# A change to a kernel

A Trainium2 kernel in raw Bass. Each change is traced through the code before it is run; then its result is given, and at the end why.

## The inputs

From the reference program:

~~~python
kernel_name = 'mk_flamingo_gated_d4_seqx_r4_5fc337'
~~~

The reference program's inputs, by name, type and shape:

~~~text
x: float32 [4, 512, 512]
ctx_512: float32 [4, 512, 128]
g_xattn: float32 [4]
g_ffn: float32 [4]
L0_xattn_W_k: float32 [128, 128]
L0_xattn_b_k: float32 [128]
L0_xattn_ln_gamma: float32 [512]
L0_xattn_ln_beta: float32 [512]
L0_ffn_W_syn: float32 [2048, 512]
L0_ffn_b_syn: float32 [2048]
L0_ffn_W_out: float32 [512, 2048]
L0_ffn_b_out: float32 [512]
L0_ffn_gamma: float32 [512]
L0_ffn_beta: float32 [512]
L1_xattn_Wq: float32 [128, 128]
L1_xattn_Wk: float32 [128, 128]
L1_xattn_gamma_raw: float32 []
L1_ffn_weight: float32 [512, 512]
L1_ffn_scale_weight: float32 [512]
L1_ffn_bias: float32 [512]
L2_xattn_Wq: float32 [2048, 512]
L2_xattn_w_kc_q: float32 [16, 128, 384]
L2_xattn_w_kc_kv: float32 [16, 128, 128]
L2_xattn_W_qr: float32 [16, 384, 64]
L2_xattn_W_kr: float32 [16, 128, 64]
L2_xattn_Wo: float32 [512, 2048]
L2_ffn_select_weight: float32 [8, 512, 8]
L2_ffn_select_mean_diff: float32 [8, 512]
L2_ffn_imp_center: float32 [8]
L2_ffn_imp_slope: float32 [8]
L2_ffn_lora_update: float32 [8, 512, 8]
L2_ffn_lora_degen: float32 [8, 512, 8]
L2_ffn_bias_w: float32 [8, 512]
L2_ffn_debias_w: float32 [8, 512]
L3_xattn_Wq: float32 [512, 512]
L3_xattn_Wkv_expand: float32 [1024, 128]
L3_xattn_Wout: float32 [512, 512]
L3_ffn_gate_w: float32 [2, 512]
L3_ffn_w_gate: float32 [2, 2048, 512]
L3_ffn_w_up: float32 [2, 2048, 512]
L3_ffn_w_down: float32 [2, 512, 2048]
~~~

## The kernel

This version passes the check below. Parts that the changes do not touch are left out, as marked.

~~~python
import math
from contextlib import ExitStack
import numpy as np
import concourse.bass as bass
from concourse import mybir
F32 = mybir.dt.float32
F32R = mybir.dt.float32r
ALU = mybir.AluOpType
ACT = mybir.ActivationFunctionType
AX = mybir.AxisListType
P = 128
B, S, D, DC = 4, 512, 512, 128
TILES = B * S // P
TB = S // P
C = D // P
HID = 2048
HC = HID // P
A_WORDS = 3 * B * S + 3 * DC + 1 + 11 * S + 16
BANK = 512
LN_EPS = 1e-5
class InOrder:
    def __init__(self, eng, sem):
        self.eng, self.sem, self.base, self.n = eng, sem, 0, 0
    def __call__(self, instruction):
        self.n += 1
        instruction.then_inc(self.sem, 1)
        self.eng.wait_ge(self.sem, self.base + self.n)
    def later(self, instruction):
        self.n += 1
        instruction.then_inc(self.sem, 1)
    def enter(self, i, per):
        outer = (self.base, self.n)
        self.base, self.n = self.base + self.n + i * per, 0
        return outer
    def leave(self, outer, turns, per):
        assert self.n == per, f"{self.sem}: {self.n} steps a turn, not {per}"
        self.base, self.n = outer[0], outer[1] + turns * per
def program(nc, inp, out, stages=8):
    ctx = ExitStack()
    with ctx:
        sems = {}
        def sem(name):
            if name not in sems:
                sems[name] = ctx.enter_context(nc.semaphore(name))
            return sems[name]
        def sb(name, shape, dt=F32, where=ctx):
            return where.enter_context(nc.sbuf_tensor(name, shape, dt))
        ps = ctx.enter_context(nc.psum_tensor("ps", [P, 8, BANK], F32))
        X = sb("X", [P, TILES, D])
        tg = sb("tg", [P, 8])
        ident = sb("ident", [P, P])
        ones = sb("ones", [P, P])
        minus_half = sb("minus_half", [P, TB])
        xn = sb("xn", [P, TB, D])
        xT_hi = sb("xT_hi", [P, C, S], F32R)
        xT_lo = sb("xT_lo", [P, C, S], F32R)
        ln_stats = sb("ln_stats", [P, TB, 6])
        ln_mv = sb("ln_mv", [P, TB, 2])
        ln_var = sb("ln_var", [P, TB])
        ln_rstd = sb("ln_rstd", [P, TB])
        abs_sums = sb("abs_sums", [P, 2 * B])
        def mm3(pe, o, l_hi, l_lo, r_hi, r_lo, start, stop):
            pe.matmul(o, l_hi, r_hi, start=start, stop=False)
            pe.matmul(o, l_hi, r_lo, start=False, stop=False)
            return pe.matmul(o, l_lo, r_hi, start=False, stop=stop)
        def plain(eng):
            eng.sem_inc(sem("plain"), 1)
        def end_stage(eng, n):
            eng.drain().then_inc(sem("stage_done"), 1)
            eng.wait_ge(sem("stage_done"), 4 * (n + 1))
        def ln_turn(s, i):
            return B * "abcdefgh".index(s) + i
        def norm_vector(dve, k, s, i, X=X):
            for j in range(TB):
                k(dve.bn_stats(ln_stats[:, j, :], X[:, i * TB + j, :]))
            for j in range(TB):
                plain(dve)
                k(dve.bn_aggr(ln_mv[:, j, :], ln_stats[:, j, :]))
            dve.tensor_scalar(ln_var[:, :], ln_mv[:, :, 1], LN_EPS, None, ALU.add).then_inc(sem("ln_var"), 1)
            dve.wait_ge(sem("ln_rstd"), ln_turn(s, i) + 1)
            for j in range(TB):
                dve.tensor_scalar(xn[:, j, :], X[:, i * TB + j, :], ln_mv[:, j, 0:1], ln_rstd[:, j:j + 1],
                                  ALU.subtract, ALU.mult).then_inc(sem("ln_xn"), 1)
            dve.wait_ge(sem("ln_xn"), TB * (ln_turn(s, i) + 1))
            for j in range(TB):
                dve.wait_ge(sem("ln_xT_hi"), TB * ln_turn(s, i) + j + 1)
                q = slice(j * P, (j + 1) * P)
                dve.tensor_tensor(xT_lo[:, :, q], ps[:, j % 2, :].rearrange("p (c t) -> p c t", c=C),
                                  xT_hi[:, :, q].bitcast(F32), ALU.subtract).then_inc(sem("ln_xT"), 1)
            dve.wait_ge(sem("ln_xT"), TB * (ln_turn(s, i) + 1))
        def norm_pool(pool, s, i):
            pool.wait_ge(sem("ln_var"), ln_turn(s, i) + 1)
            pool.tensor_tensor(ln_rstd[:, :], ln_var[:, :], minus_half[:, :], ALU.pow).then_inc(sem("ln_rstd"), 1)
        def norm_tensor(pe, s, i):
            for j in range(TB):
                pe.wait_ge(sem("ln_xn"), TB * ln_turn(s, i) + j + 1)
                if j >= 2:
                    pe.wait_ge(sem("ln_xT"), TB * ln_turn(s, i) + j - 1)
                for c in range(C):
                    t = pe.transpose(ps[:, j % 2, c * P:(c + 1) * P], xn[:, j, c * P:(c + 1) * P], ident[:, :])
                t.then_inc(sem("ln_xT_ps"), 1)
            pe.wait_ge(sem("ln_xT"), TB * (ln_turn(s, i) + 1))
        def norm_scalar(act, s, i):
            for j in range(TB):
                act.wait_ge(sem("ln_xT_ps"), TB * ln_turn(s, i) + j + 1)
                act.activation(xT_hi[:, :, j * P:(j + 1) * P], ps[:, j % 2, :].rearrange("p (c t) -> p c t", c=C),
                               ACT.Copy).then_inc(sem("ln_xT_hi"), 1)
        def search_turn(s, i):
            return (B * "bc".index(s) + i) * (ROUNDS + 1)
        def search_round(s, i):
            return (B * "bc".index(s) + i) * ROUNDS
        def search_vector(dve, k, i, data, junk, low, step, other, cand, cnt, take, kth):
            mine, theirs = slice(0, 2), slice(2, 4)
            for v in (low, step, cand):
                k.later(dve.tensor_scalar(v[:, theirs], v[:, theirs], -1.0, None, ALU.mult))
            dve.wait_ge(k.sem, k.base + k.n)
            dve.sem_inc(sem("search_set"), 1)
            plain(dve)
            with dve.Fori(0, ROUNDS // 2) as r:
                outer = k.enter(r, 2 * SEARCH_STEPS)
                for now, then in ((step, other), (other, step)):
                    k.later(dve.tensor_scalar(then[:, mine], now[:, mine], 0.5, None, ALU.mult))
                    for j in (0, 1):
                        k(dve.tensor_scalar(junk, data[:, j, :], cand[:, j:j + 1], 0.0, ALU.is_ge, ALU.add, accum_out=cnt[:, j:j + 1]))
                    k(dve.scalar_tensor_tensor(take[:, mine], cnt[:, mine], float(kth), now[:, mine], ALU.is_ge, ALU.mult))
                    k(dve.tensor_tensor(low[:, mine], low[:, mine], take[:, mine], ALU.add))
                    k(dve.tensor_tensor(cand[:, mine], low[:, mine], then[:, mine], ALU.add))
                k.leave(outer, ROUNDS // 2, 2 * SEARCH_STEPS)
        def search_vector_end(dve, k, s, i, low):
            dve.wait_ge(sem("search_try"), search_turn(s, i + 1))
            k(dve.tensor_scalar(low[:, 2:4], low[:, 2:4], -1.0, None, ALU.mult))
        def search_pool(pool, k, s, i, low, step, cand, cnt, take, kth, n):
            theirs = slice(2, 4)
# ... lines 134 to 136 left out
            with pool.Fori(0, ROUNDS) as r:
# ... lines 138 to 140 left out
                plain(pool)
                k(pool.tensor_scalar(take, cnt, float(2 * kth - n), None, ALU.is_ge))
                k(pool.tensor_tensor(take, take, step, ALU.mult))
                k.later(pool.tensor_tensor(low, low, take, ALU.add))
                k(pool.tensor_scalar(step, step, 0.5, None, ALU.mult))
                pool.tensor_tensor(cand, low, step, ALU.add).then_inc(sem("search_try"), 1)
                k.leave(outer, ROUNDS, 4)
        def search_scalar(act, s, i, data, junk, cand, cnt):
            with act.Fori(0, ROUNDS) as r:
                act.wait_ge(sem("search_try"), search_turn(s, i) + r + 1)
                t = search_round(s, i) + r
                for j in (2, 3):
                    act.activation(junk, data[:, j, :], ACT.Sign, bias=cand[:, j:j + 1], accum_out=cnt[:, j:j + 1])\
                        .then_inc(sem("search_count"), 1)
                    act.wait_ge(sem("search_count"), 2 * t + j - 1)
        stack = {}
        def mem(stage):
            stack[stage] = ExitStack()
            return lambda name, shape, dt=F32: sb(name, shape, dt, stack[stage])
        m = mem("A")
        a_ctxT = m("a_ctxT", [P, B * S])
# ... lines 162 to 172 left out
        a_st = m("a_st", [P, 16])
        m("a_pad", [P, C * HID + 2 * HID - A_WORDS])
        b_raw_syn, b_raw_out = m("b_raw_syn", [P, C * HID]), m("b_raw_out", [P, C * HID])
        stack["A"].close()
        m = mem("B")
        b_tsyn = m("b_tsyn", [P, C, HID], F32R)
        b_junk = m("b_junk", [P, 2, HID], mybir.dt.bfloat16)
        b_bsyn = m("b_bsyn", [P, HID])
        b_tout = m("b_tout", [P, HC, D], F32R)
        b_z = m("b_z", [P, TB, HID])
        b_y = m("b_y", [P, D])
        b_hT_hi, b_hT_lo = m("b_hT_hi", [P, HC, P], F32R), m("b_hT_lo", [P, HC, P], F32R)
        b_rows = m("b_rows", [P, 3, D])
        b_st = m("b_st", [P, 16])
        b_tk = m("b_tk", [P, 8, TB])
        stack["B"].close()
        b_weights = [w[:, :, :].rearrange("p a n -> p (a n)") for w in (b_tsyn, b_tout)]
        b_raw = [w[:, :] for w in (b_raw_syn, b_raw_out)]
        b_hT = [(b_hT_hi, b_hT_lo), tuple(w[:, :, :].rearrange("p c (a t) -> p (c a) t", t=P) for w in (xT_hi, xT_lo))]
        b_tmp = b_junk[:, :, :].rearrange("p a n -> p (a n)")
# ... lines 193 to 229 left out
        e_qkw_kept = nc.dram_tensor("e_qkw_kept", (E_HEADS // 2, P, 2, E_QKW), F32, kind="Internal").ap()
        e_g_kept = nc.dram_tensor("e_g_kept", (E_HEADS // 2, P, 2, 2 * D), F32, kind="Internal").ap()
# ... lines 232 to 279 left out
        def _(sp):
# ... lines 281 to 291 left out
            if stages > 1:
                for dst, src in zip(b_raw, (inp["wsynT"], inp["woutT"])):
                    sp.dma_start(dst, src).then_inc(sem("b_in"), 16)
            if stages > 1:
                sp.wait_ge(sem("stage_done"), 4)
# ... lines 297 to 338 left out
            if stages > 6:
# ... lines 340 to 344 left out
                with sp.Fori(0, B) as i:
                    sp.wait_ge(sem("g_ctx_used"), i + 1)
                    sp.dma_start(g_ctxT[:, :], inp["ctxT"][:, bass.ts(i, S)]).then_inc(sem("g_ctx_in"), 16)
            if stages > 7:
                sp.wait_ge(sem("stage_done"), 28)
# ... lines 350 to 362 left out
        def _(pool):
            k = InOrder(pool, sem("pool_steps"))
            k(pool.memset(ident[:, :], 0.0))
            k(pool.memset(ones[:, :], 1.0))
            k(pool.memset(minus_half[:, :], -0.5))
            pool.affine_select(out=ident[:, :], in_=ident[:, :], compare_op=ALU.not_equal, fill=1.0, base=0,
# ... lines 369 to 375 left out
            if stages > 1:
                with pool.Fori(0, B) as i:
                    o = k.enter(i, 4 * ROUNDS)
                    norm_pool(pool, "b", i)
                    search_pool(pool, k, "b", i, *(b_tk[:, r, :] for r in (0, 1, 3, 4, 5)), SYN_K, HID)
                    k.leave(o, B, 4 * ROUNDS)
                    for j in range(TB):
                        pool.wait_ge(sem("b_y_var"), i * TB + j + 1)
                        pool.tensor_tensor(b_st[:, 8:9], b_st[:, 7:8], minus_half[:, 0:1], ALU.pow).then_inc(sem("b_y_rstd"), 1)
                end_stage(pool, 1)
            for n, name in enumerate("cdefgh", 2):
# ... lines 387 to 459 left out
                def e_qk_scalar(turn, d):
                    u = d % 2
                    for w in range(2):
                        act.wait_ge(sem("qk_ps"), QK_AHEAD + turn * E_BODY + d * 2 + w + 1)
                        act.activation(e_qk_hi[:, u, w, :], ps[:, 2 + w, :], ACT.Copy).then_inc(sem("qk_hi"), 1)
                def e_exp_scalar(h, a, t):
                    act.wait_ge(sem("score_max"), h * TB + t + 1)
                    act.activation(e_p[:, a, t, :], ps[:, t % 2, :], ACT.Exp, bias=e_st[:, a, t:t + 1],
                                   accum_out=e_st[:, a, 4 + t:5 + t]).then_inc(sem("exp"), 1)
                def e_head_scalar(turn, hh, tail=False):
                    h = turn * E_BODY + hh
                    for what, t in E_STEPS:
                        if what == "scores" and not (tail and hh == E_BODY - 1):
                            e_exp_scalar(h + 1, (hh + 1) % 2, t)
                        if what == "turned":
                            act.wait_ge(sem("pT_ps"), h * TB + t + 1)
                            act.activation(e_pT_hi[:, t, :], ps[:, 2 + t % 2, :], ACT.Copy).then_inc(sem("pT_hi"), 1)
                    if hh % 2 == 0 and not (tail and hh == E_BODY - 2):
                        e_qk_scalar(turn, hh // 2 + 1)
                    act.wait_ge(sem("head_ps"), h + 1)
                    act.activation(e_cT_hi[:, hh % 2, :], ps[:, 1, :], ACT.Copy).then_inc(sem("head_hi"), 1)
# ... lines 481 to 534 left out
                def g_qk_scalar(n, g):
                    act.wait_ge(sem("scores_ps"), TB * (G_HEADS_BEFORE + n * 4))
                    act.activation(g_qk_hi[:, 0, :], g_qT[:, g, :], ACT.Copy).then_inc(sem("qk_hi"), 1)
                    act.activation(g_qk_hi[:, 1, :], g_kT[:, g, :], ACT.Copy).then_inc(sem("qk_hi"), 1)
                def g_v_scalar(n):
                    act.wait_ge(sem("g_v_ps"), n + 1)
                    act.activation(g_v_hi[:, :, :], ps[:, 6, :].rearrange("p (t d) -> p t d", t=TB), ACT.Copy).then_inc(sem("g_v_hi"), 1)
                def g_exp_scalar(h, hh):
                    for t in range(TB):
                        act.wait_ge(sem("score_max"), h * TB + t + 1)
                        act.activation(g_p[:, t, 0:(t + 1) * P], ps[:, t, 0:(t + 1) * P], ACT.Exp, bias=g_st[:, hh % 2, t:t + 1],
                                       accum_out=g_st[:, hh % 2, 4 + t:5 + t]).then_inc(sem("exp"), 1)
# ... lines 547 to 581 left out
                def h_gu_scalar(m_, u):
                    n = 2 * m_ + u
                    act.wait_ge(sem(f"h_gu_in{u}"), 16 * (m_ + 1))
                    act.wait_ge(sem("h_gu_ps"), n + 1)
                    act.activation(h_w_hi[:, u, 0:2 * D], h_w[:, u, 0:2 * D], ACT.Copy).then_inc(sem("h_gu_hi"), 1)
                def h_d_scalar(m_, u):
                    n = 2 * m_ + u
                    act.wait_ge(sem(f"h_d_in{u}"), 16 * (m_ + 1))
                    act.wait_ge(sem("h_down"), n + 1)
                    act.activation(h_w_hi[:, u, 2 * D:], h_w[:, u, 2 * D:], ACT.Copy).then_inc(sem("h_d_hi"), 1)
                def h_hidden_scalar(n, u):
                    act.wait_ge(sem("h_gu_ps"), n + 3)
                    act.activation(h_sg[:, u, :], ps[:, u, :], ACT.Silu).then_inc(sem("h_sg"), 1)
                    act.wait_ge(sem("h_h"), n + 3)
                    act.activation(h_h_hi[:, u, :], h_h[:, u, :], ACT.Copy).then_inc(sem("h_h_hi"), 1)
                with act.Fori(0, B) as i:
                    h_gu_scalar(i * HC, 0)
                    h_gu_scalar(i * HC, 1)
                    h_d_scalar(i * HC, 0)
                    norm_scalar(act, "h", i)
                    act.wait_ge(sem("h_logit"), i + 1)
                    act.activation(h_l[:, 2, :, :], h_l[:, 1, :, :], ACT.Exp).then_inc(sem("h_le"), 1)
                    with act.Fori(0, HC - 1) as f:
                        m_ = i * HC + f
                        h_hidden_scalar(2 * m_, 0)
                        h_gu_scalar(m_ + 1, 0)
                        h_d_scalar(m_, 1)
                        h_hidden_scalar(2 * m_ + 1, 1)
                        h_gu_scalar(m_ + 1, 1)
                        h_d_scalar(m_ + 1, 0)
                    last = (i + 1) * HC - 1
                    h_hidden_scalar(2 * last, 0)
                    h_d_scalar(last, 1)
                    h_hidden_scalar(2 * last + 1, 1)
                end_stage(act, 7)
        @block.vector
        def _(dve):
            k = InOrder(dve, sem("dve_steps"))
            dve.wait_ge(sem("x_in"), 48)
            dve.wait_ge(sem("consts"), 1)
            dve.wait_ge(sem("tg"), 1)
            dve.wait_ge(sem("weights_hi"), HI_BEFORE["a"] + 2)
            k(dve.tensor_tensor(a_ctx_lo[:, :], a_ctxT[:, :], a_ctx_hi[:, :].bitcast(F32), ALU.subtract))
            dve.tensor_tensor(a_wk_lo[:, :], a_wk[:, :], a_wk_hi[:, :].bitcast(F32), ALU.subtract).then_inc(sem("weights"), 1)
            dve.wait_ge(sem("weights"), READY["a"])
            with dve.Fori(0, B) as i:
                per = 2 * TB + TB * 9
                o = k.enter(i, per)
                norm_vector(dve, k, "a", i)
                dve.wait_ge(sem("a_kvT_hi"), i + 1)
                dve.tensor_tensor(a_kvT_lo[:, :], a_kvT[:, :], a_kvT_hi[:, :].bitcast(F32), ALU.subtract).then_inc(sem("a_kvT"), 1)
                dve.wait_ge(sem("a_kv_hi"), i + 1)
                dve.tensor_tensor(a_kv_lo[:, :, :], ps[:, 3, :].rearrange("p (t d) -> p t d", t=TB),
                                  a_kv_hi[:, :, :].bitcast(F32), ALU.subtract).then_inc(sem("a_kv"), 1)
                dve.wait_ge(sem("a_oT_hi"), i + 1)
                dve.tensor_tensor(a_oT_lo[:, :], ps[:, 4, :], a_oT_hi[:, :].bitcast(F32), ALU.subtract).then_inc(sem("a_oT"), 1)
                for j in range(TB):
                    n = i * TB + j
                    sim = ps[:, 5 + j % 2, :]
                    dve.wait_ge(sem("a_sim_ps"), n + 1)
                    k(dve.bn_stats(a_st[:, 0:6], sim))
                    plain(dve)
                    k(dve.bn_aggr(a_st[:, 11:13], a_st[:, 0:6]))
                    dve.tensor_scalar(a_st[:, 7:8], a_st[:, 12:13], float(D) ** -1, 1e-6, ALU.mult, ALU.add).then_inc(sem("a_sim_var"), 1)
                    dve.wait_ge(sem("a_sim_rstd"), n + 1)
                    k(dve.tensor_scalar(a_st[:, 13:14], a_st[:, 8:9], float(D) ** -0.5, None, ALU.mult))
                    dve.tensor_scalar(a_sim[:, :], sim, a_st[:, 11:12], a_st[:, 13:14], ALU.subtract, ALU.mult)\
                        .then_inc(sem("a_sim_used"), 1)
                    dve.wait_ge(sem("a_sim_used"), n + 1)
                    k(dve.tensor_tensor(a_sim[:, :], a_sim[:, :], a_gamma[:, :], ALU.mult))
                    k(dve.tensor_tensor(a_sim[:, :], a_sim[:, :], a_beta[:, :], ALU.add))
                    k(dve.tensor_reduce(a_st[:, 6:7], a_sim[:, :], AX.X, ALU.max))
                    dve.tensor_scalar(a_st[:, 9:10], a_st[:, 6:7], -1.0, None, ALU.mult).then_inc(sem("a_max"), 1)
                    dve.wait_ge(sem("a_exp"), n + 1)
                    k(dve.reciprocal(a_st[:, 14:15], a_st[:, 10:11]))
                    k(dve.tensor_tensor(a_st[:, 15:16], a_st[:, 14:15], tg[:, 0:1], ALU.mult))
                    k(dve.scalar_tensor_tensor(X[:, n, :], a_exp[:, :], a_st[:, 15:16], X[:, n, :], ALU.mult, ALU.add))
                if stages > 1:
                    dve.wait_ge(sem("b_in"), 32)
                    for w in range(2):
                        dve.tensor_reduce(abs_sums[:, bass.ds(i + w * B, 1)], b_raw[w][:, bass.ts(i, HID)], AX.X, ALU.add,
                                           apply_absolute_value=True).then_inc(sem("b_abs"), 1)
                k.leave(o, B, per)
            end_stage(dve, 0)
            if stages > 1:
                dve.wait_ge(sem("b_abs"), 2 * B)
                for w in range(2):
                    dve.tensor_reduce(b_st[:, w:w + 1], abs_sums[:, w * B:(w + 1) * B], AX.X, ALU.add).then_inc(sem("b_abs"), 1)
                dve.wait_ge(sem("b_abs_ps"), 1)
                for w, (dst, raw) in enumerate(zip(b_weights, b_raw)):
                    k(dve.tensor_scalar(b_st[:, 2 + w:3 + w], ps[:, 2, w:w + 1], 1.0 / (HID * D), None, ALU.mult))
                    k(dve.tensor_scalar(b_st[:, 4:5], b_st[:, 2 + w:3 + w], 1e-8, 0.5, ALU.add, ALU.mult))
                    k(dve.tensor_scalar(b_st[:, 5:6], b_st[:, 4:5], -1.0, None, ALU.mult))
                    for h in range(2):
                        half = slice(h * 2 * HID, (h + 1) * 2 * HID)
                        k(dve.tensor_scalar(b_tmp, raw[:, half], b_st[:, 5:6], None, ALU.is_lt))
                        k(dve.scalar_tensor_tensor(dst[:, half], raw[:, half], b_st[:, 4:5], b_tmp, ALU.is_gt, ALU.subtract))
                dve.wait_ge(sem("b_rows_in"), 64)
                k(dve.tensor_scalar(b_rows[:, 1:3, :], b_rows[:, 1:3, :], tg[:, 4:5], None, ALU.mult))
                dve.sem_inc(sem("weights"), 1)
                with dve.Fori(0, B) as i:
                    per = 2 * TB + TB + 3 + 3 + ROUNDS * SEARCH_STEPS + 1 + TB + TB * 7
                    o = k.enter(i, per)
                    norm_vector(dve, k, "b", i)
                    for j in range(TB):
                        for q in range(4):
                            n = (i * TB + j) * 4 + q
                            dve.wait_ge(sem("b_z_ps"), n + 1)
                            dve.scalar_tensor_tensor(b_z[:, j, q * BANK:(q + 1) * BANK], ps[:, 4 + q, :], b_st[:, 2:3],
                                                     b_bsyn[:, q * BANK:(q + 1) * BANK], ALU.mult, ALU.add).then_inc(sem("b_z_used"), 1)
                    low, step, other, cand, cnt, take = (b_tk[:, r, :] for r in range(6))
                    dve.wait_ge(sem("b_z_used"), 16 * (i + 1))
                    for j in range(TB):
                        k(dve.tensor_reduce(step[:, j:j + 1], b_z[:, j, :], AX.X, ALU.max))
                    k(dve.tensor_scalar(step, step, 0.0, 0.5, ALU.max, ALU.mult))
                    k(dve.memset(low, 0.0))
                    k(dve.tensor_copy(cand, step))
                    search_vector(dve, k, i, b_z, b_junk[:, 0, :], low, step, other, cand, cnt, take, SYN_K)
                    search_vector_end(dve, k, "b", i, low)
                    for j in range(TB):
                        k(dve.scalar_tensor_tensor(b_z[:, j, :], b_z[:, j, :], low[:, j:j + 1], b_z[:, j, :], ALU.is_ge, ALU.mult))
                        dve.sem_inc(sem("b_h"), 1)
                    def b_hT_vector(j):
                        n = i * TB + j
                        for q in range(4):
                            hi, lo = (w[:, 4 * q:4 * q + 4, :] for w in b_hT[j % 2])
                            dve.wait_ge(sem("b_hT_hi"), n * 4 + q + 1)
                            dve.tensor_tensor(lo, ps[:, q, :].rearrange("p (c t) -> p c t", c=4), hi.bitcast(F32), ALU.subtract)\
                                .then_inc(sem("b_hT"), 1)
                    b_hT_vector(0)
                    for j in range(TB):
                        n = i * TB + j
                        if j + 1 < TB:
                            b_hT_vector(j + 1)
                        dve.wait_ge(sem("b_y_ps"), n + 1)
                        dve.scalar_tensor_tensor(b_y[:, :], ps[:, 4 + j % 2, :], b_st[:, 3:4], xn[:, j, :], ALU.mult, ALU.add)\
                            .then_inc(sem("b_y_used"), 1)
                        dve.wait_ge(sem("b_y_used"), n + 1)
                        k(dve.tensor_tensor(b_y[:, :], b_y[:, :], b_rows[:, 0, :], ALU.add))
                        k(dve.bn_stats(b_st[:, 9:15], b_y[:, :]))
                        plain(dve)
                        k(dve.bn_aggr(b_st[:, 4:6], b_st[:, 9:15]))
                        dve.tensor_scalar(b_st[:, 7:8], b_st[:, 5:6], LN_EPS, None, ALU.add).then_inc(sem("b_y_var"), 1)
                        dve.wait_ge(sem("b_y_rstd"), n + 1)
                        k(dve.tensor_scalar(b_y[:, :], b_y[:, :], b_st[:, 4:5], b_st[:, 8:9], ALU.subtract, ALU.mult))
                        k(dve.tensor_tensor(b_y[:, :], b_y[:, :], b_rows[:, 1, :], ALU.mult))
                        k(dve.tensor_tensor(b_y[:, :], b_y[:, :], b_rows[:, 2, :], ALU.add))
                        k(dve.tensor_tensor(X[:, n, :], X[:, n, :], b_y[:, :], ALU.add))
                    k.leave(o, B, per)
                end_stage(dve, 1)
            if stages > 2:
                dve.wait_ge(sem("c_in"), 48)
                dve.wait_ge(sem("weights_hi"), HI_BEFORE["c"] + 2)
                k(dve.tensor_tensor(c_ctx_lo[:, :], c_ctxT[:, :], c_ctx_hi[:, :].bitcast(F32), ALU.subtract))
                dve.tensor_tensor(c_w_lo[:, :, :], c_w[:, :, :], c_w_hi[:, :, :].bitcast(F32), ALU.subtract).then_inc(sem("weights"), 1)
                dve.wait_ge(sem("c_g"), 1)
                k(dve.tensor_scalar(c_g[:, 1:2], c_g[:, 1:2], 1.0, None, ALU.add))
                k(dve.reciprocal(c_g[:, 1:2], c_g[:, 1:2]))
                k(dve.tensor_scalar(c_g[:, 2:3], c_g[:, 1:2], -1.0, 1.0, ALU.mult, ALU.add))
                k(dve.tensor_tensor(c_g[:, 2:3], c_g[:, 2:3], tg[:, 1:2], ALU.mult))
                k(dve.tensor_scalar(c_g[:, 3:4], c_g[:, 1:2], 0.5, None, ALU.mult))
                k(dve.tensor_tensor(c_g[:, 3:4], c_g[:, 3:4], tg[:, 1:2], ALU.mult))
                with dve.Fori(0, B) as i:
# ... lines 745 to 753 left out
                    for j in range(TB):
                        k(dve.tensor_reduce(step[:, j:j + 1], c_sim[:, j, :], AX.X, ALU.max))
                        k(dve.tensor_reduce(low[:, j:j + 1], c_sim[:, j, :], AX.X, ALU.min))
                    k(dve.tensor_tensor(step, step, low, ALU.subtract))
                    k(dve.tensor_scalar(step, step, 0.5, None, ALU.mult))
                    k(dve.tensor_tensor(cand, low, step, ALU.add))
                    search_vector(dve, k, i, c_sim, c_junk[:, 0, :], low, step, other, cand, cnt, take, SIM_K)
                    search_vector_end(dve, k, "c", i, low)
                    dve.wait_ge(sem("c_e"), TB * (i + 1))
                    for j in range(TB):
                        k(dve.tensor_scalar(c_a[:, j, :], c_a[:, j, :], 1.0, None, ALU.add))
                        k(dve.reciprocal(c_a[:, j, :], c_a[:, j, :]))
                        k(dve.scalar_tensor_tensor(c_a[:, j, :], c_sim[:, j, :], low[:, j:j + 1], c_a[:, j, :], ALU.is_ge, ALU.mult))
# ... lines 767 to 776 left out
            if stages > 3:
                dve.wait_ge(sem("d_in"), 48)
                for c in range(C):
                    dve.tensor_tensor(d_w[:, c, :], d_w[:, c, :], d_rows[:, 0, :], ALU.mult).then_inc(sem("d_ws"), 1)
                k(dve.tensor_scalar(d_rows[:, 1, :], d_rows[:, 1, :], tg[:, 5:6], None, ALU.mult))
                dve.wait_ge(sem("weights_hi"), HI_BEFORE["d"] + 1)
                dve.tensor_tensor(d_w_lo[:, :, :], d_w[:, :, :], d_w_hi[:, :, :].bitcast(F32), ALU.subtract).then_inc(sem("weights"), 1)
# ... lines 784 to 796 left out
            if stages > 4:
                dve.wait_ge(sem("e_tables"), 32)
                dve.memset(e_zero[:, :].bitcast(F32), 0.0).then_inc(sem("e_zero"), 1)
                def e_qk_vector(turn, d):
                    u = d % 2
                    for w in range(2):
                        dve.wait_ge(sem("qk_hi"), turn * E_BODY + d * 2 + w + 1)
                        dve.tensor_tensor(e_qk_lo[:, u, w, :], ps[:, 2 + w, :], e_qk_hi[:, u, w, :].bitcast(F32), ALU.subtract)\
                            .then_inc(sem("qk"), 1)
                def e_max_vector(h, a, t):
                    dve.wait_ge(sem("scores_ps"), h * TB + t + 1)
                    dve.tensor_reduce(e_st[:, a, t:t + 1], ps[:, t % 2, :], AX.X, ALU.max, negate=True).then_inc(sem("score_max"), 1)
                def e_scale_vector(h, a):
                    dve.wait_ge(sem("exp"), TB * (h + 1))
                    k(dve.reciprocal(e_st[:, a, 8:12], e_st[:, a, 4:8]))
                    for t in range(TB):
                        dve.tensor_scalar(e_p[:, a, t, :], e_p[:, a, t, :], e_st[:, a, 8 + t:9 + t], None, ALU.mult).then_inc(sem("e_p"), 1)
                def e_head_vector(turn, hh, tail=False):
                    h = turn * E_BODY + hh
# ... lines 816 to 884 left out
            if stages > 5:
# ... lines 886 to 891 left out
                with dve.Fori(0, B) as i:
# ... lines 893 to 903 left out
                    score, pri = f_g[:, 2, :, :], f_g[:, 3, :, :]
                    k(dve.tensor_reduce(score, f_sq[:, :, :].rearrange("p t (n s) -> p t n s", n=8), AX.X, ALU.add))
                    dve.wait_ge(sem("f_xx"), TB * (i + 1))
                    for j in range(TB):
                        k(dve.tensor_scalar(f_a[:, j, P:F_N], f_a[:, j, P:F_N], f_xx[:, j:j + 1], None, ALU.add))
                    k(dve.reciprocal(f_g[:, 4, :, :], f_a[:, :, P:F_N]))
                    k(dve.tensor_tensor(score, score, f_g[:, 4, :, :], ALU.mult))
# ... lines 911 to 916 left out
                    gate = f_g[:, 1, :, :]
                    k(dve.tensor_scalar(gate, gate, 1.0, None, ALU.add))
                    k(dve.reciprocal(gate, gate))
                    top = f_s[:, 0, :]
                    k(dve.tensor_reduce(top, gate, AX.X, ALU.max))
                    k(dve.tensor_tensor(pri, gate, top.unsqueeze(2).broadcast_to([P, TB, 8]), ALU.is_ge))
                    for j in range(TB):
                        k(dve.tensor_tensor(pri[:, j, :], pri[:, j, :], f_rows[:, 2, :], ALU.mult))
                    k(dve.tensor_reduce(f_s[:, 1, :], pri, AX.X, ALU.max))
                    hot = f_m[:, :, 64:72]
                    k(dve.tensor_tensor(hot, pri, f_s[:, 1, :].unsqueeze(2).broadcast_to([P, TB, 8]), ALU.is_equal))
                    for j in range(TB):
                        dve.tensor_tensor(f_m[:, j, 0:64].rearrange("p (n h) -> p n h", n=8),
                                          f_a[:, j, 64:P].rearrange("p (n h) -> p n h", n=8),
                                          hot[:, j, :].unsqueeze(2).broadcast_to([P, 8, 8]), ALU.mult).then_inc(sem("f_m"), 1)
                    k(dve.tensor_scalar(f_s[:, 2, :], top, tg[:, 6:7], None, ALU.mult))
                    k(dve.tensor_scalar(f_s[:, 3, :], f_s[:, 2, :], -1.0, tg[:, 6:7], ALU.mult, ALU.add))
                    dve.wait_ge(sem("f_mT_hi"), i + 1)
# ... lines 935 to 944 left out
            if stages > 6:
# ... lines 946 to 951 left out
                def g_qk_vector(n, g):
                    for w, src in enumerate((g_qT, g_kT)):
                        dve.wait_ge(sem("qk_hi"), G_HEADS_BEFORE + n * 2 + w + 1)
                        dve.tensor_tensor(g_qk_lo[:, w, :], src[:, g, :], g_qk_hi[:, w, :].bitcast(F32), ALU.subtract).then_inc(sem("qk"), 1)
                def g_v_vector(n):
                    dve.wait_ge(sem("g_v_hi"), n + 1)
                    dve.tensor_tensor(g_v_lo[:, :, :], ps[:, 6, :].rearrange("p (t d) -> p t d", t=TB), g_v_hi[:, :, :].bitcast(F32), ALU.subtract)\
                        .then_inc(sem("g_v"), 1)
                def g_diag_vector(h, hh):
                    dve.wait_ge(sem("exp"), (h + 1) * TB)
                    k(dve.reciprocal(g_st[:, hh % 2, 4:8], g_st[:, hh % 2, 4:8]))
                    for t in range(TB):
                        dve.tensor_scalar(g_diag[:, t, :], ident[:, :], g_st[:, hh % 2, 4 + t:5 + t], None, ALU.mult).then_inc(sem("g_diag"), 1)
                def g_max_vector(h, hh):
                    for t in range(TB):
                        dve.wait_ge(sem("scores_ps"), h * TB + t + 1)
                        dve.tensor_reduce(g_st[:, hh % 2, t:t + 1], ps[:, t, 0:(t + 1) * P], AX.X, ALU.max, negate=True).then_inc(sem("score_max"), 1)
                def g_heads_vector(n, g, tail):
                    for hh in range(4):
# ... lines 971 to 1010 left out
            if stages > 7:
# ... lines 1012 to 1014 left out
                def h_gu_vector(n, u):
                    dve.wait_ge(sem("h_gu_hi"), n + 1)
                    dve.tensor_tensor(h_w_lo[:, u, 0:2 * D], h_w[:, u, 0:2 * D], h_w_hi[:, u, 0:2 * D].bitcast(F32), ALU.subtract)\
                        .then_inc(sem("h_gu_used"), 1)
                def h_d_vector(n, u):
                    dve.wait_ge(sem("h_d_hi"), n + 1)
                    dve.tensor_tensor(h_w_lo[:, u, 2 * D:], h_w[:, u, 2 * D:], h_w_hi[:, u, 2 * D:].bitcast(F32), ALU.subtract)\
                        .then_inc(sem("h_d_used"), 1)
                def h_hidden_vector(n, u, e):
                    dve.wait_ge(sem("h_sg"), n + 1)
                    k(dve.tensor_tensor(h_sg[:, u, :], ps[:, 2 + u, :], h_sg[:, u, :], ALU.mult))
                    dve.tensor_tensor(h_h[:, u, :], h_sg[:, u, :], h_gain[:, e, :], ALU.mult).then_inc(sem("h_h"), 1)
                    dve.wait_ge(sem("h_h_hi"), n + 1)
                    dve.tensor_tensor(h_h_lo[:, u, :], h_h[:, u, :], h_h_hi[:, u, :].bitcast(F32), ALU.subtract).then_inc(sem("h_h_lo"), 1)
                with dve.Fori(0, B) as i:
# ... lines 1030 to 1037 left out
                    k(dve.tensor_copy(h_l[:, 0, :, :], ps[:, 0, 0:2 * TB].rearrange("p (t e) -> p t e", t=TB)))
                    k(dve.tensor_reduce(h_s[:, 0, :], h_l[:, 0, :, :], AX.X, ALU.max))
                    dve.tensor_tensor(h_l[:, 1, :, :], h_l[:, 0, :, :], h_s[:, 0, :].unsqueeze(2).broadcast_to([P, TB, 2]), ALU.subtract)\
                        .then_inc(sem("h_logit"), 1)
                    dve.wait_ge(sem("h_le"), i + 1)
                    ee = h_l[:, 2, :, :]
                    k(dve.tensor_reduce(h_s[:, 1, :], ee, AX.X, ALU.add))
                    k(dve.reciprocal(h_s[:, 1, :], h_s[:, 1, :]))
                    k(dve.tensor_tensor(h_l[:, 3, :, :], ee, h_s[:, 1, :].unsqueeze(2).broadcast_to([P, TB, 2]), ALU.mult))
                    p0, p1 = h_l[:, 3, :, 0], h_l[:, 3, :, 1]
                    k(dve.tensor_tensor(h_l[:, 4, :, 1], p1, p0, ALU.is_gt))
                    k(dve.tensor_scalar(h_l[:, 4, :, 0], h_l[:, 4, :, 1], -1.0, 1.0, ALU.mult, ALU.add))
                    k(dve.tensor_tensor(h_l[:, 5, :, :], h_l[:, 4, :, :], h_l[:, 3, :, :], ALU.mult))
                    k(dve.tensor_scalar(h_l[:, 5, :, :], h_l[:, 5, :, :], tg[:, 7:8], None, ALU.mult))
                    for n in range(2 * TB):
                        e, j = n // TB, n % TB
                        t = dve.tensor_scalar(h_diag[:, e, j * P:(j + 1) * P], ident[:, :], h_l[:, 5, j, e:e + 1], None, ALU.mult)
                        k(t) if n < 2 * TB - 1 else t.then_inc(sem("h_diag"), 1)
                    dve.wait_ge(sem("h_gain_ps"), i + 1)
                    dve.tensor_copy(h_gain[:, :, :], ps[:, 2:4, :]).then_inc(sem("h_gain"), 1)
                    dve.wait_ge(sem("h_gain"), i + 1)
                    for e in range(2):
                        turns = HC // 2 - e
                        plain(dve)
                        with dve.Fori(0, turns) as f:
                            o2 = k.enter(f, 2)
                            n = first + e * HC + 2 * f
                            h_hidden_vector(n, 0, e)
                            h_gu_vector(n + 2, 0)
                            h_d_vector(n + 1, 1)
                            h_hidden_vector(n + 1, 1, e)
                            h_gu_vector(n + 3, 1)
                            h_d_vector(n + 2, 0)
                        k.leave(o2, turns, 2)
                    last = first + 2 * HC - 2
                    h_hidden_vector(last, 0, 1)
                    h_d_vector(last + 1, 1)
                    h_hidden_vector(last + 1, 1, 1)
                    dve.wait_ge(sem("h_y_ps"), i + 1)
                    for j in range(TB):
                        n = i * TB + j
                        dve.tensor_tensor(X[:, n, :], ps[:, 4 + j, :], X[:, n, :], ALU.add).then_inc(sem("h_y_used"), 1)
                    dve.wait_ge(sem("h_y_used"), TB * (i + 1))
                    k.leave(o, B, per)
                end_stage(dve, 7)
        @block.tensor
        def _(pe):
            pe.wait_ge(sem("consts"), 1)
            pe.wait_ge(sem("weights"), READY["a"])
            with pe.Fori(0, B) as i:
                norm_tensor(pe, "a", i)
                mm3(pe, ps[:, 2, :], a_wk_hi[:, :], a_wk_lo[:, :], a_ctx_hi[:, bass.ts(i, S)], a_ctx_lo[:, bass.ts(i, S)],
                    True, True).then_inc(sem("a_kvT_ps"), 1)
                pe.wait_ge(sem("a_kvT"), i + 1)
                for j in range(TB):
                    t = pe.transpose(ps[:, 3, j * P:(j + 1) * P], a_kvT[:, j * P:(j + 1) * P], ident[:, :])
                t.then_inc(sem("a_kv_ps"), 1)
                pe.wait_ge(sem("a_kv"), i + 1)
                for j in range(TB):
                    t = mm3(pe, ps[:, 4, :], a_kv_hi[:, j, :], a_kv_lo[:, j, :], xT_hi[:, j, :], xT_lo[:, j, :], j == 0, j == TB - 1)
                t.then_inc(sem("a_oT_ps"), 1)
                pe.wait_ge(sem("a_oT"), i + 1)
                for j in range(TB):
                    if j >= 2:
                        pe.wait_ge(sem("a_sim_used"), i * TB + j - 1)
                    q = slice(j * P, (j + 1) * P)
                    mm3(pe, ps[:, 5 + j % 2, :], a_oT_hi[:, q], a_oT_lo[:, q], a_kvT_hi[:, :], a_kvT_lo[:, :], True, True)\
                        .then_inc(sem("a_sim_ps"), 1)
            end_stage(pe, 0)
            if stages > 1:
                pe.wait_ge(sem("b_abs"), 2 * B + 2)
                pe.matmul(ps[:, 2, 0:2], ones[:, :], b_st[:, 0:2], start=True, stop=True).then_inc(sem("b_abs_ps"), 1)
                pe.wait_ge(sem("weights"), READY["b"])
                with pe.Fori(0, B) as i:
                    norm_tensor(pe, "b", i)
                    for j in range(TB):
                        for q in range(4):
                            n = (i * TB + j) * 4 + q
                            if j >= 1:
                                pe.wait_ge(sem("b_z_used"), n - 3)
                            for c in range(C):
                                for part in (xT_hi, xT_lo):
                                    t = pe.matmul(ps[:, 4 + q, :], part[:, c, j * P:(j + 1) * P], b_tsyn[:, c, q * BANK:(q + 1) * BANK],
                                                  start=(c == 0 and part is xT_hi), stop=(c == C - 1 and part is xT_lo))
                            t.then_inc(sem("b_z_ps"), 1)
                    def b_turn_tensor(j):
                        n = i * TB + j
                        pe.wait_ge(sem("b_h"), n + 1)
                        if j:
                            pe.wait_ge(sem("b_hT"), 4 * n)
                        for q in range(4):
                            for c in range(4):
                                t = pe.transpose(ps[:, q, c * P:(c + 1) * P], b_z[:, j, (4 * q + c) * P:(4 * q + c + 1) * P], ident[:, :])
                            t.then_inc(sem("b_hT_ps"), 1)
                    b_turn_tensor(0)
                    for j in range(TB):
                        n = i * TB + j
                        if j + 1 < TB:
                            b_turn_tensor(j + 1)
                        pe.wait_ge(sem("b_hT"), 4 * (n + 1))
                        if j >= 2:
                            pe.wait_ge(sem("b_y_used"), n - 1)
                        hi, lo = b_hT[j % 2]
                        for c in range(HC):
                            pe.matmul(ps[:, 4 + j % 2, :], hi[:, c, :], b_tout[:, c, :], start=c == 0, stop=False)
                            t = pe.matmul(ps[:, 4 + j % 2, :], lo[:, c, :], b_tout[:, c, :], start=False, stop=c == HC - 1)
                        t.then_inc(sem("b_y_ps"), 1)
                    pe.wait_ge(sem("b_y_used"), TB * (i + 1))
                end_stage(pe, 1)
            if stages > 2:
                pe.wait_ge(sem("weights"), READY["c"])
                with pe.Fori(0, B) as i:
                    norm_tensor(pe, "c", i)
                    for w in range(2):
                        mm3(pe, ps[:, 2 + w, :], c_w_hi[:, w, :], c_w_lo[:, w, :], c_ctx_hi[:, bass.ts(i, S)],
                            c_ctx_lo[:, bass.ts(i, S)], True, True).then_inc(sem("c_qk_ps"), 1)
                    pe.wait_ge(sem("c_qk"), 2 * (i + 1))
                    for j in range(TB):
                        if j >= 2:
                            pe.wait_ge(sem("c_sim"), i * TB + j - 1)
                        q = slice(j * P, (j + 1) * P)
                        mm3(pe, ps[:, 4 + j % 2, :], c_qk_hi[:, 0, q], c_qk_lo[:, 0, q], c_qk_hi[:, 1, :], c_qk_lo[:, 1, :],
                            True, True).then_inc(sem("c_sim_ps"), 1)
                    pe.wait_ge(sem("c_A"), i + 1)
                    for j in range(TB):
                        if j >= 2:
                            pe.wait_ge(sem("c_AT_used"), i * TB + j - 1)
                        for c in range(TB):
                            t = pe.transpose(ps[:, 6 + j % 2, c * P:(c + 1) * P], c_a[:, c, j * P:(j + 1) * P], ident[:, :])
                        t.then_inc(sem("c_AT_ps"), 1)
                    pe.wait_ge(sem("c_AT_used"), TB * (i + 1))
                end_stage(pe, 2)
            if stages > 3:
                pe.wait_ge(sem("weights"), READY["d"])
                with pe.Fori(0, B) as i:
                    norm_tensor(pe, "d", i)
                    for j in range(TB):
# ... lines 1175 to 1183 left out
            if stages > 4:
                def e_qk_tensor(turn, d, h=None):
                    u = d % 2
                    if h is not None:
                        pe.wait_ge(sem("pT"), h * TB + TB - 1)
                    pe.wait_ge(sem(f"e_qkw_in{u}"), 16 * (turn + d // 2 + 1))
# ... lines 1190 to 1193 left out
                    t.then_inc(sem("qk_ps"), 1)
                    if h is not None:
                        pe.wait_ge(sem("pT"), h * TB + TB)
                    t = mm3(pe, ps[:, 3, :], w[0][:, 4 * P:5 * P], w[1][:, 4 * P:5 * P], e_kT_hi[:, :], e_kT_lo[:, :], True, True)
                    t.then_inc(sem("qk_ps"), 1)
                def e_scores_tensor(h, a, u, t_, first=False):
                    r, q = slice(a * E_R, (a + 1) * E_R), slice(t_ * P, (t_ + 1) * P)
                    if t_ >= 2 or not first:
                        pe.wait_ge(sem("exp"), h * TB + t_ - 1)
                    mm3(pe, ps[:, t_ % 2, :], e_qk_hi[r, u, 0, q], e_qk_lo[r, u, 0, q], e_qk_hi[r, u, 1, :], e_qk_lo[r, u, 1, :], True, True)\
                        .then_inc(sem("scores_ps"), 1)
# ... lines 1205 to 1217 left out
                def e_head_tensor(turn, hh, tail=False, first=False):
# ... lines 1219 to 1222 left out
                    for what, c in E_STEPS:
                        if what == "scores" and more:
                            if c == 1:
                                pe.wait_ge(sem("head_out"), h) if not first else None
                            e_scores_tensor(h + 1, (hh + 1) % 2, (hh + 1) // 2 % 2, c)
                        if what == "turned":
# ... lines 1229 to 1290 left out
            if stages > 5:
                pe.wait_ge(sem("weights"), READY["f"])
                for c in range(C):
                    t = pe.matmul(ps[:, 2, 0:F_N], ones[:, :], f_q[:, c, :], start=c == 0, stop=c == C - 1)
                t.then_inc(sem("f_const_ps"), 1)
                with pe.Fori(0, B) as i:
# ... lines 1297 to 1316 left out
            if stages > 6:
                pe.wait_ge(sem("weights"), READY["g"])
                def g_scores_tensor(h, hh):
                    r = slice(hh * G_HD, (hh + 1) * G_HD)
                    for t_ in range(TB):
                        pe.wait_ge(sem("exp"), h * TB + t_ - TB + 1)
                        q, w = slice(t_ * P, (t_ + 1) * P), (t_ + 1) * P
                        mm3(pe, ps[:, t_, 0:w], g_qk_hi[r, 0, q], g_qk_lo[r, 0, q], g_qk_hi[r, 1, 0:w], g_qk_lo[r, 1, 0:w], True, False)
                        pe.matmul(ps[:, t_, q], g_ident_r[:, :], g_mask_r[:, :], start=False, stop=True).then_inc(sem("scores_ps"), 1)
                def g_v_tensor(n, g):
                    for t_ in range(TB):
                        q, col = slice(t_ * P, (t_ + 1) * P), bass.ds(g * P + D, P)
                        t = mm3(pe, ps[:, 6, q], g_ctx_hi[:, q], g_ctx_lo[:, q], g_wkv_hi[:, col], g_wkv_lo[:, col], True, True)
                    t.then_inc(sem("g_v_ps"), 1)
# ... lines 1331 to 1385 left out
            if stages > 7:
                pe.wait_ge(sem("weights"), READY["h"])
                pe.wait_ge(sem("h_zero"), 1)
                def h_gate_up(n, u):
                    pe.wait_ge(sem("h_gu_used"), n + 3)
                    pe.wait_ge(sem("h_h"), n + 1)
                    for w in range(2):
                        for c in range(C):
                            q = slice(w * D + c * P, w * D + (c + 1) * P)
                            t = mm3(pe, ps[:, 2 * w + u, :], h_w_hi[:, u, q], h_w_lo[:, u, q], xT_hi[:, c, :], xT_lo[:, c, :], c == 0, c == C - 1)
                    t.then_inc(sem("h_gu_ps"), 1)
                def h_down(n, u):
                    pe.wait_ge(sem("h_d_used"), n + 3)
                    pe.wait_ge(sem("h_h_lo"), n + 1)
                    for j in range(TB):
                        q = slice(j * P, (j + 1) * P)
                        for a, b in ((h_h_hi, h_w_hi), (h_h_hi, h_w_lo), (h_h_lo, h_w_hi)):
                            t = pe.matmul(ps[:, 4 + j, :], a[:, u, q], b[:, u, 2 * D:], start=False, stop=False, skip_group_check=True)
                    t.then_inc(sem("h_down"), 1)
                with pe.Fori(0, B) as i:
# ... lines 1406 to 1415 left out
                    for e in range(2):
                        t = pe.matmul(ps[:, 2 + e, :], ones[:, :], h_diag[:, e, :], start=True, stop=True)
                    t.then_inc(sem("h_gain_ps"), 1)
                    pe.wait_ge(sem("h_gain"), i + 1)
# ... lines 1420 to 1437 left out
NEG = -1.0e30
HI_BEFORE = {"a": 0, "c": 2, "d": 4, "f": 5, "g": 7, "h": 12}
READY = {stage: n + 1 for n, stage in enumerate("abcdfgh")}
E_HEADS, E_R, E_CQ = 16, 64, 384
E_CUTS = np.cumsum([0, E_CQ, 3 * E_R, D, DC, D]).tolist()
E_RAW = E_CUTS[-1]
E_QKW = C * P + P
E_BODY = 4
E_VECTOR_STEPS = [('scores', 0), ('turned', 0), ('scores', 1), ('turned', 1), ('scores', 2), ('scores', 3), ('turned', 2), ('turned', 3)]
E_STEPS = (("scores", 0), ("turned", 0), ("turned", 1), ("scores", 1), ("out", (0, 1)), ("scores", 2), ("turned", 2),
           ("out", (2,)), ("scores", 3), ("turned", 3), ("out", (3,)))
QK_AHEAD = 3
E_TURNS = E_HEADS // E_BODY
F_N, F_K = 136, 72
G_HD = 32
G_HEADS_BEFORE = B * E_HEADS
G_SCALE = float(1.0 / np.sqrt(np.float32(32)))
H_BLOB = 3 * D
SYN_K = max(1, int(HID * (1.0 - 0.9)))
ROUNDS = 26
SEARCH_STEPS = 6
SIM_K = max(1, int(S * 0.3))
# ... lines 1460 to 1462 left out
    def cut(a):
        return f(a.reshape(a.shape[0] // P, P, a.shape[1]).transpose(1, 0, 2))
# ... lines 1465 to 1484 left out
def rope():
    inv = (1.0 / np.float32(10000.0) ** (np.arange(0, DC, 2, dtype=np.float32) / np.float32(DC))).astype(np.float32)
    freqs = np.arange(S, dtype=np.float32)[:, None] * inv[None, :]
    sin, cos = (np.repeat(t(freqs).astype(np.float32), 2, axis=-1) for t in (np.sin, np.cos))
    sin = np.concatenate([-sin[:, :DC // 2], sin[:, DC // 2:]], 1)
    return {n: np.ascontiguousarray(t.reshape(TB, P, DC).transpose(1, 0, 2)) for n, t in (("cos", cos), ("sin", sin))}
def heads(v):
    h = E_HEADS
    kcq = v["L2_xattn_w_kc_q"].transpose(0, 2, 1).reshape(h, 3, P, P).transpose(0, 2, 1, 3).reshape(h, P, -1)
    wqr = v["L2_xattn_W_qr"].reshape(h, 3, P, E_R).transpose(0, 2, 1, 3).reshape(h, P, -1)
    wq = v["L2_xattn_Wq"].reshape(h, P, D)
    wkv = v["L2_xattn_w_kc_kv"]
    wo = v["L2_xattn_Wo"].T.reshape(h, P, D)
    a = np.concatenate([kcq, wqr, wq, wkv, wo], 2)
    return np.ascontiguousarray(a.reshape(h // 2, 2, P, -1).transpose(0, 2, 1, 3))
def select_ffn(v, cut):
    sw, up = (v[n].transpose(1, 0, 2) for n in ("L2_ffn_select_weight", "L2_ffn_lora_update"))
    mean, deb = v["L2_ffn_select_mean_diff"].T, v["L2_ffn_debias_w"].T
    w = np.concatenate([sw.reshape(D, 64), up.reshape(D, 64), mean], 1)
    q = np.concatenate([np.repeat(mean, 8, 1), np.repeat(deb, 8, 1), mean], 1)
    d = np.concatenate([v["L2_ffn_lora_degen"].transpose(0, 2, 1).reshape(64, D), v["L2_ffn_bias_w"]], 0)
    return {"l2_fw": cut(w), "l2_fq": cut(q), "l2_fd": np.ascontiguousarray(d),
            "l2_center": v["L2_ffn_imp_center"], "l2_slope": v["L2_ffn_imp_slope"],
            "order": np.arange(8, 0, -1).astype(np.float32)}
def experts(v):
    g, u = (v[n].reshape(2, HC, P, C, P).transpose(0, 1, 4, 3, 2).reshape(2, HC, P, D) for n in ("L3_ffn_w_gate", "L3_ffn_w_up"))
    d = v["L3_ffn_w_down"].transpose(0, 2, 1).reshape(2, HC, P, D)
    return np.ascontiguousarray(np.concatenate([g, u, d], 3)).reshape(2 * HC, P, H_BLOB)
def kernel(**inputs):
    import concourse.bacc as _bacc
    from concourse.bass_utils import run_bass_kernel_spmd as _run
    nc = _bacc.Bacc("TRN2", target_bir_lowering=False, num_devices=1)
    arrays = {f"in_{name}": a for name, a in layout({k: np.asarray(a) for k, a in inputs.items()}).items()}
    args = {name[3:]: nc.dram_tensor(name, a.shape, mybir.dt.from_np(a.dtype), kind="ExternalInput").ap()
            for name, a in arrays.items()}
    out = nc.dram_tensor("out_0", (P, TILES, D), F32, kind="ExternalOutput").ap()
    program(nc, args, out)
    r = _run(nc, [arrays], core_ids=[0])
    return np.ascontiguousarray(r.results[0]["out_0"].transpose(1, 0, 2)).reshape(B, S, D)
~~~

## The check

Each version is built for the chip and then run in the instruction-level simulator with its race detector on. The run must end, and the outputs must be finite and agree with the reference within bounds. A version can fail by a data race, a semaphore race, a deadlock, NaN or inf, wrong values, a read of memory that it has not written, or a refusal by the build. The simulator fills memory that was never written with NaN and refuses most reads of bytes that still belong to an earlier tile.

## Change 1, to the kernel above

~~~diff
--- before.py
+++ after.py
@@ -58,7 +58,6 @@
         ln_mv = sb("ln_mv", [P, TB, 2])
         ln_var = sb("ln_var", [P, TB])
         ln_rstd = sb("ln_rstd", [P, TB])
-        abs_sums = sb("abs_sums", [P, 2 * B])
         def mm3(pe, o, l_hi, l_lo, r_hi, r_lo, start, stop):
             pe.matmul(o, l_hi, r_hi, start=start, stop=False)
             pe.matmul(o, l_hi, r_lo, start=False, stop=False)
@@ -656,19 +655,14 @@
                     k(dve.reciprocal(a_st[:, 14:15], a_st[:, 10:11]))
                     k(dve.tensor_tensor(a_st[:, 15:16], a_st[:, 14:15], tg[:, 0:1], ALU.mult))
                     k(dve.scalar_tensor_tensor(X[:, n, :], a_exp[:, :], a_st[:, 15:16], X[:, n, :], ALU.mult, ALU.add))
-                if stages > 1:
-                    dve.wait_ge(sem("b_in"), 32)
-                    for w in range(2):
-                        dve.tensor_reduce(abs_sums[:, bass.ds(i + w * B, 1)], b_raw[w][:, bass.ts(i, HID)], AX.X, ALU.add,
-                                           apply_absolute_value=True).then_inc(sem("b_abs"), 1)
                 k.leave(o, B, per)
             end_stage(dve, 0)
             if stages > 1:
-                dve.wait_ge(sem("b_abs"), 2 * B)
                 for w in range(2):
-                    dve.tensor_reduce(b_st[:, w:w + 1], abs_sums[:, w * B:(w + 1) * B], AX.X, ALU.add).then_inc(sem("b_abs"), 1)
-                dve.wait_ge(sem("b_abs_ps"), 1)
+                    dve.wait_ge(sem("b_in"), 32)
+                    dve.tensor_reduce(b_st[:, w:w + 1], b_raw[w], AX.X, ALU.add, apply_absolute_value=True).then_inc(sem("b_abs"), 1)
                 for w, (dst, raw) in enumerate(zip(b_weights, b_raw)):
+                    dve.wait_ge(sem("b_abs_ps"), w + 1)
                     k(dve.tensor_scalar(b_st[:, 2 + w:3 + w], ps[:, 2, w:w + 1], 1.0 / (HID * D), None, ALU.mult))
                     k(dve.tensor_scalar(b_st[:, 4:5], b_st[:, 2 + w:3 + w], 1e-8, 0.5, ALU.add, ALU.mult))
                     k(dve.tensor_scalar(b_st[:, 5:6], b_st[:, 4:5], -1.0, None, ALU.mult))
@@ -1105,8 +1099,9 @@
                         .then_inc(sem("a_sim_ps"), 1)
             end_stage(pe, 0)
             if stages > 1:
-                pe.wait_ge(sem("b_abs"), 2 * B + 2)
-                pe.matmul(ps[:, 2, 0:2], ones[:, :], b_st[:, 0:2], start=True, stop=True).then_inc(sem("b_abs_ps"), 1)
+                for w in range(2):
+                    pe.wait_ge(sem("b_abs"), w + 1)
+                    pe.matmul(ps[:, 2, w:w + 1], ones[:, :], b_st[:, w:w + 1], start=True, stop=True).then_inc(sem("b_abs_ps"), 1)
                 pe.wait_ge(sem("weights"), READY["b"])
                 with pe.Fori(0, B) as i:
                     norm_tensor(pe, "b", i)
~~~

### Trace

1. Hunks in order.
 - Hunk 1 drops `abs_sums`, [128, 8] F32, 32 bytes a partition.
 - Hunk 2 drops, from DVE's stage A loop, the wait on `b_in` and the two partial reduces that raised `b_abs` 8 times. After stage A it drops the wait for `2 * B` and the reduces of `abs_sums`. It adds two full reduces of `b_raw[w]` into `b_st[:, w:w + 1]`, each after `b_in >= 32`. The wait on `b_abs_ps` moves into the weight loop as `w + 1`.
 - Hunk 3 replaces the single PE matmul into `ps[:, 2, 0:2]` by two, into columns 0 and 1 of bank 2. They wait for `b_abs` 1 and 2, and each raises `b_abs_ps`.

2. Space and names. The persistent area shrinks by 32 bytes, so every later tensor moves down together. The stage A/B overlay keeps its shape. The only printed users of `abs_sums` are the removed lines, so no name is left dangling.

3. Is `b_raw[w]` written and still intact when it is now read after stage A? The SP queue sends both loads with `.then_inc(sem("b_in"), 16)`, and 32 is the full count of both, which closes the read of unwritten bytes. In the overlay, stage A's region is padded, by its formula, to `C * HID + 2 * HID` = 12288 words. Stage B's first three tensors take 8192 + 2048 (two bf16 rows of 2048) + 2048 = 12288 words. So `b_tout` begins about where `b_raw_syn` begins. The first DVE write to `b_tout` is in the w = 1 pass. Both reduces and the whole w = 0 pass precede it on DVE, and each w = 0 step is waited through `k`. The raw bytes are intact for both reduces.

4. Does `b_st` overlap something live from stage A or B's raw data? `b_st` was written at the same point before, after `end_stage(dve, 0)`, which waits `stage_done >= 4` from all four compute engines. It lies after `b_tout`, `b_z`, `b_y`, `b_hT_*` and `b_rows`: 12288 + 8192 + 8192 + 512 + 4096 + 1536 = 34816 words from the overlay base. The raw tensors end at about 12288 + 16384 = 28672. No overlap.

5. Operands. The reduce takes [128, 8192] F32 from SBUF to [128, 1], with the absolute-value flag used as in the old line. The matmul takes a plain F32 `ones` as stationary and one F32 column as moving, into F32 PSUM within bank 2. Nothing here breaks an engine or memory rule stated for these operands.

6. Counts. `b_abs` now goes 0, 1, 2, and the printed waits are PE's 1 and 2. `b_abs_ps` goes 1, 2, and DVE waits 1 (w = 0), then 2 (w = 1). DVE issues both reduces before any wait on PE, so neither engine waits in a cycle. The removed reduces used `.then_inc(sem("b_abs"), 1)`, not `k`, so `per = 2 * TB + TB * 9` = 44 stays right: 8 from the norm, 9 in each of four `j` turns. Each semaphore is raised by one in-order engine only. `b_abs >= 1` is therefore met by the first reduce, and no rival increment is seen.

7. Values. Does the second `start=True` damage column 0? The Trainium skill's PSUM page states that the first-matmul flag clears bits of the whole bank on those quadrants, not the data. Column 0 keeps its finished sum, and nothing accumulates there later. The sum of 8192 absolute values is only rounded in another order than four sums of 2048. Scale and threshold could move in the last bits, which is no clear value fault.

8. Use of bank 2 by both engines, by hand.
 - DVE: reduce 0 raises `b_abs` to 1. Reduce 1 runs over 8192 elements and raises it to 2.
 - PE: after `b_abs >= 1` it writes `ps[:, 2, 0:1]` and raises `b_abs_ps` to 1, probably while reduce 1 still runs. It then waits for `b_abs >= 2`.
 - At the end of reduce 1 both engines become free. PE issues the matmul into `ps[:, 2, 1:2]`. DVE has `b_abs_ps >= 1` already met and issues `k(dve.tensor_scalar(b_st[:, 2 + w:3 + w], ps[:, 2, w:w + 1], ...` with w = 0, a read of bank 2.

9. Does any line order that read with matmul 1? From PE to DVE, the read waits only for `b_abs_ps >= 1`, which matmul 0 meets. The wait for 2 comes at w = 1, after the read. From DVE to PE, matmul 1 waits only for `b_abs >= 2`, raised by reduce 1 and not by the read. `weights`, the next semaphore PE waits on, comes after matmul 1. So the PE write and the DVE read of bank 2, all 128 partitions, are unordered and become ready at almost the same moment. The columns differ, 0 against 1. The PSUM page states that a TensorE write and a VectorE access on one bank and quadrant at once collide even at disjoint columns, and asks for semaphores by bank. The old code had one matmul for both columns, completed before either read, so it had no such pair.

10. Remaining places. Does PE's read of `b_st[:, 1:2]` meet DVE's writes? Those go to columns 2, 4 and 5 meanwhile, so the bytes are disjoint in SBUF. Column 3 is written after `b_abs_ps >= 2`. The w = 1 read of `ps[:, 2, 1:2]` follows matmul 1 through `b_abs_ps >= 2`. PE's next write of bank 2 is in `b_turn_tensor`, after `b_h`, which DVE raises long after these reads. Stage A's readers of bank 2 finish before `stage_done` reaches 4. These all close.

11. Weighing. Data lifetime, counts, operands and arithmetic hold. What remains is the bank 2 pair: matmul 1 writing against DVE's w = 0 read. No printed wait separates it, and its timing makes an overlap likely. If the detector compared only bytes, the disjoint columns would escape it, which is the main doubt. Since a PSUM bank conflict counts as a data race, the forecast is that the run stops there.

Verdict before the run: it fails with a data race (chance of passing: 33 in 100).

### Result

The version failed with a data race.

~~~text
PsumBankConflict: PSUM bank conflict (core 0): PE WRITE(ps) and the earlier DVE READ(ps) both use PSUM bank 2, partitions 0-31, and nothing orders them: the earlier instruction is DVE instruction #277 and engine PE is only synchronized with DVE instructions through #276.
Prior Instruction I-2150 : DVE TensorScalarPtr wait:S[b_abs_ps]>=1 out=[dt.float32@b_st_set+2:[[16, 128], [1, 1]]] in=[dt.float32@ps_set+1024:[[4096, 128], [1, 1]], 0.00000095367431640625] op0=AluOpType.mult reverse0=False op1=AluOpType.bypass reverse1=False apply_transpose=False is_tensor_scalar_addr=False is_scalar_tensor_tensor=False is_tensor_tensor_scan=False negate_second_output=False  update:S[dve_steps]++1
Current Instruction I-5101 :  PE Matmult wait:S[b_abs]>=2 out=[dt.float32@ps_set+1025:[[4096, 128], [1, 1]]] in=[dt.float32@b_st_set+1:[[16, 128], [1, 1]], dt.float32@ones_set:[[128, 128], [1, 128]]] start_tensor_calc=True stop_tensor_calc=True tile_size=(128, 128) tile_position=(0, 0)  update:S[b_abs_ps]++1
~~~

## Trying a fix

Step 9 found it: I-5101, matmul 1 waiting `b_abs` >= 2, writes `ps_set+1025`, while I-2150, DVE's w = 0 read of `ps_set+1024`, is DVE #277; PE knows DVE only through #276. Giving each sum its own bank keeps the early first read.

~~~diff
--- before.py
+++ after.py
@@ -664,5 +664,5 @@
                 for w, (dst, raw) in enumerate(zip(b_weights, b_raw)):
                     dve.wait_ge(sem("b_abs_ps"), w + 1)
-                    k(dve.tensor_scalar(b_st[:, 2 + w:3 + w], ps[:, 2, w:w + 1], 1.0 / (HID * D), None, ALU.mult))
+                    k(dve.tensor_scalar(b_st[:, 2 + w:3 + w], ps[:, 2 + w, 0:1], 1.0 / (HID * D), None, ALU.mult))
                     k(dve.tensor_scalar(b_st[:, 4:5], b_st[:, 2 + w:3 + w], 1e-8, 0.5, ALU.add, ALU.mult))
                     k(dve.tensor_scalar(b_st[:, 5:6], b_st[:, 4:5], -1.0, None, ALU.mult))
@@ -1102,5 +1102,5 @@
                 for w in range(2):
                     pe.wait_ge(sem("b_abs"), w + 1)
-                    pe.matmul(ps[:, 2, w:w + 1], ones[:, :], b_st[:, w:w + 1], start=True, stop=True).then_inc(sem("b_abs_ps"), 1)
+                    pe.matmul(ps[:, 2 + w, 0:1], ones[:, :], b_st[:, w:w + 1], start=True, stop=True).then_inc(sem("b_abs_ps"), 1)
                 pe.wait_ge(sem("weights"), READY["b"])
                 with pe.Fori(0, B) as i:
~~~

Matmul 1 now writes bank 3 while DVE may read bank 2, and the w = 1 read waits for `b_abs_ps` >= 2. Stage A's users of bank 3 end before `stage_done` reaches 4, and `b_turn_tensor` rewrites it only after `b_h`. No count or space changes. The remaining risk is a later fault hidden by the stop, such as the reduces' later reads of the raw weights, though the overlay arithmetic clears it. Chance of passing: 92 in 100.

The patched version passed the check.

The patched version passed, so the run confirms that two banks separate the second matmul from DVE's first read; it was not run on a chip. The patch cures the fault and adds no wait: both matmuls and their counted waits stay as the change set them. It gives up only the shared bank. The two hunks were tested together, not alone. Making DVE wait for `b_abs_ps` >= 2 before its w = 0 read would also order the pair, but would give up the early first read; that was not run.

## Why change 1 failed

The deciding rule, from the message and from the Trainium skill's PSUM page, is that two engines must be ordered by PSUM bank and quadrant, not by address. In the kernel before the change one matmul wrote both columns, and DVE waited for it before either read.

A chip would be exposed too (not run): the skill page measured a TensorE write against a VectorE read as `PSUM_COLLISION`, even at disjoint columns, and here both likely start when the second reduce ends.

The trace in hindsight. The forecast was right. Step 9 decided it: it asked for an ordering in both directions between matmul 1 and the w = 0 read and found none, after step 8 had shown both becoming ready at the end of reduce 1.

The deciding steps 8 and 9 hold. The recounted figures hold too: 34816 words, and 44 steps a turn.

The result settles step 11's doubt: the checker tracks banks, not only bytes, and reports disjoint columns. The patched version agrees, since moving the second sum to bank 3 was enough. The finding did not rest on left-out lines, though step 3 took stage A's size from `A_WORDS` while lines 162 to 172, which hold most of its tensors, are left out; "probably while reduce 1 still runs" in step 8 was a timing guess that the finding did not need.

To carry over. When one PSUM write with a later read is split into per-item writes and reads with counted waits, check that each later write to the same bank and quadrant is ordered with the other engine's earlier reads, even where the columns are disjoint.
